# A change to a kernel

A Trainium2 kernel in raw Bass. Each change is traced through the code before it is run; then its result is given, and at the end why.

## The inputs

From the reference program:

~~~python
kernel_name = 'mk_gnn_preln_d1_gnn_r64_26ff06'
~~~

The reference program's inputs, by name, type and shape:

~~~text
x: float32 [100000, 64]
src: int32 [25000]
dst: int32 [25000]
edge_attr_4: float32 [25000, 4]
L0_gnn_deg_hist: float32 [11]
L0_gnn_weight: float32 [1, 64, 64]
L0_gnn_W_e: float32 [3, 64]
L0_gnn_b_e: float32 [64]
L0_gnn_W_pre: float32 [192, 64]
L0_gnn_b_pre: float32 [64]
L0_gnn_W_post: float32 [832, 64]
L0_gnn_b_post: float32 [64]
L0_gnn_W_ih: float32 [192, 64]
L0_gnn_W_hh: float32 [192, 64]
L0_gnn_b_ih: float32 [192]
L0_gnn_b_hh: float32 [192]
~~~

## The kernel

This version passes the check below. Parts that the changes do not touch are left out, as marked.

~~~python
import concourse.bass as bass
from concourse import mybir
from contextlib import ExitStack
NODES, C, EDGES = 100000, 64, 25000
P = 128
BLOCKS = 25
GROUPS = 32
ROWS = P * GROUPS
STRIDE = (NODES - ROWS) // (BLOCKS - 1)
CHUNKS = 4
GC = GROUPS // CHUNKS
TILES = 8
EB = P * TILES
HALF = EB // 2
TH = TILES // 2
ALL_TILES = BLOCKS * TILES
EDGES_PADDED = BLOCKS * EB
RC = EDGES_PADDED // P
OUT_OF_RANGE = 1 << 20
BIG = 1.5e38
EPS = 1e-5
PARTS = 3
AR = 5
KEEP_ROW = PARTS * PARTS * AR
PER_STEP = 28
assert STRIDE * (BLOCKS - 1) + ROWS == NODES and EDGES <= EDGES_PADDED
class At:
    def __init__(self, j, off):
        self.j, self.off = j, off
    def times(self, per, plus=0):
        c = per * self.off + plus
        return c if self.j is None else self.j * (2 * per) + c
    def pair(self, per):
        c = per * (self.off // 2 + 1)
        return c if self.j is None else self.j * per + c
    def next(self, n=1):
        return At(self.j, self.off + n)
    @property
    def par(self):
        return self.off % 2
def wait(e, sem, value):
    if isinstance(value, int) and value <= 0:
        return
    e.wait_ge(sem, value)
def gnn_kernel(nc, x, gidx, key_l, next_l, key_r, prev_r, key_b, attr_r, ew_l, ident, w_t, w_pre, w_post,
               wih_t, whh_t, we_t, b_pre, b_post, bih_c, bhh_c, bih_r, bhh_r, deg_hist, out):
    f32, bf16, i32 = mybir.dt.float32, mybir.dt.bfloat16, mybir.dt.int32
    ALU, ACT, AX = mybir.AluOpType, mybir.ActivationFunctionType, mybir.AxisListType.X
    ctx = ExitStack()
    with ctx:
        def sb(name, shape, dt=f32):
            return ctx.enter_context(nc.sbuf_tensor(name, shape, dt))
        def pb(name, shape):
            return ctx.enter_context(nc.psum_tensor(name, shape, f32))
        def sem(name):
            return ctx.enter_context(nc.semaphore(name))
        cnt_rows = nc.dram_tensor("cnt_rows", (P, RC), f32, kind="Internal").ap()
        keep_rows = nc.dram_tensor("keep_rows", (P, RC), bf16, kind="Internal").ap()
        attr_rows = nc.dram_tensor("attr_rows", (PARTS * AR, P, RC), bf16, kind="Internal").ap()
        wau_rows = nc.dram_tensor("wau_rows", (AR, PARTS, C), bf16, kind="Internal").ap()
        late_cell = nc.dram_tensor("late_cell", (BLOCKS, 1), i32, kind="Internal").ap()
        parked = nc.dram_tensor("parked", (BLOCKS, P, TILES * C), f32, kind="Internal").ap()
        bias_rows = nc.dram_tensor("bias_rows", (1, PARTS, 4 * C), bf16, kind="Internal").ap()
        GIDX = sb("GIDX", [P, ALL_TILES * 2], i32)
        SIDX = sb("SIDX", [P, ALL_TILES], i32)
        COEFS = sb("COEFS", [P, ALL_TILES, 4])
        ID = sb("ID", [P, P])
        DW = sb("DW", [P, 4, P])
        DB = sb("DB", [P, 4])
        QW = sb("QW", [P, P])
        WAUG = sb("WAUG", [P, P], bf16)
        SELK = sb("SELK", [P, P], bf16)
        OW1 = sb("OW1", [P, 3 * C])
        OW2 = sb("OW2", [P, 3 * C])
        SW = sb("SW", [P, 4 * C])
        SBIAS = sb("SBIAS", [P, 2, 4 * C], bf16)
        ONESB = sb("ONESB", [P, P], bf16)
        ATT = [sb(f"ATT{i}", [P, EB], bf16) for i in range(2)]
        X = [sb(f"X{i}", [P, GROUPS, C]) for i in range(2)]
        XN = [sb(f"XN{i}", [P, GROUPS, C]) for i in range(2)]
        SQ = sb("SQ", [P, GROUPS, C])
        HT = [sb(f"HT{i}", [P, 512]) for i in range(2)]
        SR = [sb(f"SR{i}", [P, 512]) for i in range(2)]
        SZ = [sb(f"SZ{i}", [P, 512]) for i in range(2)]
        T = sb("T", [P, 512])
        U = [sb(f"U{i}", [P, 512]) for i in range(2)]
        NN = [sb(f"NN{i}", [P, 512]) for i in range(2)]
        D = sb("D", [P, 512])
        Y = [sb(f"Y{i}", [P, 512]) for i in range(2)]
        SUM = sb("SUM", [P, GROUPS + 2 * TILES])
        MEAN = sb("MEAN", [P, GROUPS + 2 * TILES])
        SSQ = sb("SSQ", [P, GROUPS + 2 * TILES])
        VAR = sb("VAR", [P, GROUPS + 2 * TILES])
        RSTD = sb("RSTD", [P, GROUPS + 2 * TILES])
        IX = [sb(f"IX{i}", [P, 2 * TILES], i32) for i in range(2)]
        XG = [sb(f"XG{i}", [P, TILES, 2, C]) for i in range(2)]
        EC = sb("EC", [P, TILES, 2, C])
        ESQ = sb("ESQ", [P, TILES * 2, C])
        RW = sb("RW", [P, TILES, 2])
        V = sb("V", [P, TILES, 2 * C])
        HO = [sb(f"HO{i}", [P, TILES, 2 * C]) for i in range(2)]
        XD = [sb(f"XD{i}", [P, TILES, C]) for i in range(2)]
        COEF = [sb(f"COEF{i}", [P, TILES, 4]) for i in range(2)]
        VTS = sb("VTS", [P, EB])
        H = sb("H", [P, HALF])
        CAP = sb("CAP", [P, HALF])
        S = sb("S", [P, EB])
        MX = [sb(f"MX{i}", [P, EB]) for i in range(2)]
        MS = sb("MS", [P, TILES, 2 * C])
        M2 = sb("M2", [P, TILES, C])
        MST = sb("MST", [P, EB])
        T1 = sb("T1", [P, TH, 2 * C])
        OS = sb("OS", [P, TH, C])
        HOT = sb("HOT", [P, EB])
        RZ = sb("RZ", [P, TILES, 2 * C])
        TG = sb("TG", [P, TH, C])
        UG = sb("UG", [P, TILES, C])
        NG = sb("NG", [P, TILES, C])
        DG = sb("DG", [P, TILES, C])
        RES = [sb(f"RES{i}", [P, TILES, C]) for i in range(2)]
        SIX = [sb(f"SIX{i}", [P, TILES], i32) for i in range(2)]
        TIN = pb("TIN", [P, 512])
        TOUT = pb("TOUT", [P, 512])
        GATE = pb("GATE", [P, 4, 512])
        EP = pb("EP", [P, EB])
        EPT = EP[:, :].rearrange("p (t c) -> p t c", c=2 * C)
        EPW = EP[:, :].rearrange("p (t c) -> p t c", c=4 * C)
        KL = sb("KL", [P, ALL_TILES], i32)
        NL = sb("NL", [P, ALL_TILES], i32)
        KR = sb("KR", [P, RC], i32)
        PR = sb("PR", [P, RC], i32)
        spare = XN[1][:, :, :].rearrange("p g c -> p (g c)")
        AR_IN = spare[:, 0:4 * RC].rearrange("p (k c) -> p k c", k=4)
        EW = sb("EW", [P, ALL_TILES])
# ... lines 135 to 137 left out
        LATE = sb("LATE", [1, BLOCKS + 1], i32)
        LATEC = sb("LATEC", [BLOCKS, 4])
        LATEI = sb("LATEI", [BLOCKS, 1], i32)
        KB = SQ[0:BLOCKS, :, :].rearrange("p g c -> p (g c)")[:, 0:EB].bitcast(i32)
        KBF = SQ[0:BLOCKS, :, :].rearrange("p g c -> p (g c)")[:, EB:2 * EB]
        IDX = sb("IDX", [P, RC])
        KEEP = sb("KEEP", [P, RC], bf16)
        LOC = sb("LOC", [P, RC])
        CARRY = sb("CARRY", [1, P + 1])
        LAST = sb("LAST", [P, 1])
        CNT_R = sb("CNT_R", [P, RC])
        CNT_T = sb("CNT_T", [RC // 2, 2, P])
        AE = spare[:, 4 * RC:(4 + AR) * RC].rearrange("p (k c) -> p k c", k=AR)
        APART = X[1][:, :, :].rearrange("p g c -> p (g c)").bitcast(bf16)[:, 0:PARTS * AR * RC]\
            .rearrange("p (i k c) -> p i k c", i=PARTS, k=AR)
        ONE = sb("ONE", [P, 1])
        ZERO1 = sb("ZERO1", [P, 1])
        WT2 = sb("WT2", [C, 2, C])
        WPRE = sb("WPRE", [C, 3, C])
        WP0 = sb("WP0", [C, C])
        STDW = sb("STDW", [C, 3, C])
        WIHD = sb("WIHD", [C, 3, 2, C])
        WIH2 = sb("WIH2", [P, 3 * C])
        WHH2 = sb("WHH2", [P, 3 * C])
        WET = sb("WET", [C, 4])
        WAU = sb("WAU", [AR, C])
        WAUR = sb("WAUR", [AR, C])
        WAUP = sb("WAUP", [AR, PARTS, C], bf16)
        BPC = sb("BPC", [C, 1])
        BV = sb("BV", [C, 1])
        BIC = sb("BIC", [P, 3])
        BHC = sb("BHC", [P, 3])
        BIR = sb("BIR", [1, 3 * C])
        BHR = sb("BHR", [1, 3 * C])
        BROW = sb("BROW", [1, 4 * C])
        BRES = sb("BRES", [1, 4 * C])
        BPART = sb("BPART", [1, PARTS, 4 * C], bf16)
        DH = sb("DH", [P, 11])
        LDH = sb("LDH", [P, 11])
        AVG = sb("AVG", [P, 1])
        IAVG = sb("IAVG", [P, 1])
        LG = sb("LG", [P, ALL_TILES])
        ILG = sb("ILG", [P, ALL_TILES])
        NOEDGE = sb("NOEDGE", [P, 8])
        M1D = sb("M1D", [C, 2, C])
        names = """setup_loaded ident_loaded zeroed flags_made iota_made logs_ready split_saved split_loaded
# ... lines 184 to 187 left out
            vt_done vt_copied qk_done qk_evac scan_done st_done ms_read v_ready std_ready
            t2_done t2_copied o_done od_done t3_done t3_copied g_done sig_g gru_u tanh_g mix_done res_done
            gathered0 gathered1 scattered0 scattered1 late_made late_saved late_loaded any_late park_loaded park_index park_done gather_index scatter_index count_seen""".split()
        q = {n: sem(n) for n in names}
        x_loaded, stored, att_loaded, gathered, scattered = (
            [q[n + "0"], q[n + "1"]] for n in ("x_loaded", "stored", "att_loaded", "gathered", "scattered"))
        def rows(t, start):
            return t[bass.ds(start, ROWS), :].rearrange("(p g) c -> p g c", p=P)
# ... lines 196 to 213 left out
        SETUP_LOADS = 16 * len(loads)
        block = ctx.enter_context(nc.Block())
        def spread(ap, n):
            return ap.unsqueeze(len(ap.shape)).to_broadcast(list(ap.shape) + [n])
# ... lines 218 to 220 left out
        def _(sp):
# ... lines 222 to 257 left out
            def load_attributes(b):
                start = b.times(EB)
                start = start if isinstance(start, int) else sp.snap(start)
                wait(sp, q["qk_done"], b.next(-1).times(2))
                for j in range(PARTS):
                    sp.dma_start(ATT[b.par][j * PARTS * AR:(j + 1) * PARTS * AR, :], attr_flat[:, bass.ds(start, EB)])\
                        .then_inc(att_loaded[b.par], 16)
                sp.dma_start(ATT[b.par][KEEP_ROW:KEEP_ROW + 1, :], keep_flat[:, bass.ds(start, EB)])\
                    .then_inc(att_loaded[b.par], 16)
            load_attributes(At(None, 0))
            def step(i, more=True):
                here = i.times(STRIDE)
                here = here if isinstance(here, int) else sp.snap(here)
                if i.j is not None or i.off > 0:
                    sp.wait_ge(stored[1 - i.par], i.next(-1).pair(16))
                    sp.sem_inc(q["blocks_final"], 1)
                if more:
                    then = i.next().times(STRIDE)
                    then = then if isinstance(then, int) else sp.snap(then)
                    sp.dma_start(X[1 - i.par][:, :, :], rows(x, then)).then_inc(x_loaded[1 - i.par], 16)
                    load_attributes(i.next())
                sp.wait_ge(q["out_done"], i.times(CHUNKS, CHUNKS))
                sp.dma_start(rows(out, here), X[i.par][:, :, :]).then_inc(stored[i.par], 16)
# ... lines 281 to 289 left out
        def _(pool):
# ... lines 291 to 307 left out
                      allow_small_or_imprecise_dtypes=True).then_inc(q["iota_made"], 1)
            pool.wait_ge(q["setup_loaded"], SETUP_LOADS)
            pool.wait_ge(q["tables_ready"], 1)
            pool.wait_ge(q["any_late"], 1)
            bound = pool.to_reg(NODES - 1)
            any_late = pool.value_load(LATE[0:1, BLOCKS:BLOCKS + 1], min_val=0, max_val=1)
            def seen(sem, count):
                wait(pool, sem, count)
                pool.sem_inc(q["count_seen"], 1)
            def gather(b, part):
                if part == 0:
                    at = b.times(2 * TILES)
                    at = at if isinstance(at, int) else pool.snap(at)
                    pool.tensor_copy(IX[b.par][:, :], GIDX[:, bass.ds(at, 2 * TILES)]).then_inc(q["gather_index"], 1)
                    if b.j is not None or b.off > 1:
                        keep_x(b.next(-2))
                        seen(q["xd_kept"], b.times(1, -1))
                    seen(q["gather_index"], b.times(1, 1))
                for t in range(TH * part, TH * part + TH):
                    for w in range(2):
                        pool.indirect_dma_start(
                            XG[b.par][:, t, w, :], None, x,
                            bass.IndirectOffsetOnAxis(IX[b.par][:, 2 * t + w:2 * t + w + 1], 0),
                            bounds_check=bound, oob_is_err=False).then_inc(gathered[b.par], 16)
            def keep_x(b):
                pool.tensor_copy(XD[b.par][:, :, :], XG[b.par][:, :, 0, :]).then_inc(q["xd_kept"], 1)
            def centre_edges(b):
                seen(q["means_ready"], b.times(2, 1))
                wait_h = b.times(1)
                if not (isinstance(wait_h, int) and wait_h <= 0):
                    seen(q["h_kept"], wait_h)
                pool.tensor_tensor(EC[:, :, :, :].rearrange("p t w c -> p (t w) c"),
                                   XG[b.par][:, :, :, :].rearrange("p t w c -> p (t w) c"),
                                   spread(MEAN[:, E0:E1], C), ALU.subtract).then_inc(q["ec_ready"], 1)
            def centre_rows(b):
                seen(q["means_ready"], b.times(2, 2))
                wait_td = b.next(-1).times(CHUNKS)
                if not (isinstance(wait_td, int) and wait_td <= 0):
                    seen(q["td_done"], wait_td)
                pool.tensor_tensor(XN[b.par][:, :, :], X[b.par][:, :, :], spread(MEAN[:, 0:E0], C), ALU.subtract)\
                    .then_inc(q["xc_ready"], 1)
            def finish(b):
                if b.j is not None or b.off > 1:
                    seen(scattered[b.par], b.next(-2).pair(16 * TILES))
                seen(q["xd_kept"], b.times(1, 1))
                seen(q["mix_done"], b.times(1, 1))
                pool.tensor_tensor(RES[b.par][:, :, :], DG[:, :, :], XD[b.par][:, :, :], ALU.add)\
                    .then_inc(q["res_done"], 1)
            def scatter(b, last=False):
                at = b.times(TILES)
                at = at if isinstance(at, int) else pool.snap(at)
                pool.tensor_copy(SIX[b.par][:, :], SIDX[:, bass.ds(at, TILES)]).then_inc(q["scatter_index"], 1)
                seen(q["res_done"], b.times(1, 1))
                seen(q["scatter_index"], b.times(1, 1))
                seen(q["blocks_final"], BLOCKS if last else b.times(1, 2))
                send(b)
            def rows_to_out(index, results, done):
                for t in range(TILES):
                    pool.indirect_dma_start(
                        out, bass.IndirectOffsetOnAxis(index[:, t:t + 1], 0), results[:, t, :], None,
                        bounds_check=bound, oob_is_err=False).then_inc(done, 16)
            def send(b):
                number = b.times(1)
                number = number if isinstance(number, int) else pool.snap(number)
                with pool.If(any_late > 0):
                    for t in range(TILES):
                        pool.dma_start(parked[bass.ds(number, 1), :, C * t:C * t + C].rearrange("a p c -> p (a c)"),
                                       RES[b.par][:, t, :]).then_inc(scattered[b.par], 16)
                with pool.Else():
                    rows_to_out(SIX[b.par], RES[b.par], scattered[b.par])
            def step(i, rows=True, more=True, ends=True):
                if ends:
                    finish(i.next(-2))
                    scatter(i.next(-2))
                if more:
                    gather(i.next(2), 0)
                else:
                    keep_x(i)
                if rows:
                    centre_edges(i.next())
                    centre_rows(i.next())
                if more:
                    gather(i.next(2), 1)
            for b in range(2):
                for part in range(2):
                    gather(At(None, b), part)
                if b == 0:
                    centre_edges(At(None, 0))
                    centre_rows(At(None, 0))
            step(At(None, 0), ends=False)
            step(At(None, 1), ends=False)
            with pool.Fori(0, (BLOCKS - 5) // 2) as j:
                step(At(j, 2))
# ... lines 401 to 405 left out
            for b in range(BLOCKS - 3, BLOCKS):
                if b == BLOCKS - 1:
                    keep_x(At(None, b))
                    finish(At(None, b))
                scatter(At(None, b), last=True)
            for par in range(2):
                pool.wait_ge(scattered[par], 16 * TILES * ((BLOCKS + 1 - par) // 2))
# ... lines 413 to 428 left out
        def _(dve):
            done = [0]
            base = [At(None, 0), 0]
            def chained(ins):
                ins.then_inc(q["chain"], 1)
                done[0] += 1
            def settle():
                dve.wait_ge(q["chain"], base[0].times(PER_STEP, base[1] + done[0]))
            def link(ins):
                chained(ins)
                settle()
# ... lines 440 to 505 left out
            for i in range(PARTS):
                link(copy(WAUP[:, i, :], WAU[:, :] if i == 0 else WAUR[:, :]))
                if i < PARTS - 1:
                    link(tt(WAUR[:, :], WAU[:, :] if i == 0 else WAUR[:, :], WAUP[:, i, :], ALU.subtract))
            dve.sem_inc(q["flags_made"], 1)
            for i in range(PARTS):
                link(copy(BPART[:, i, :], BROW[:, :] if i == 0 else BRES[:, :]))
                if i < PARTS - 1:
                    link(tt(BRES[:, :], BROW[:, :] if i == 0 else BRES[:, :], BPART[:, i, :], ALU.subtract))
            dve.sem_inc(q["flags_made"], 1)
            dve.wait_ge(q["prep"], 4)
# ... lines 517 to 550 left out
            def edge_means(b):
                dve.wait_ge(gathered[b.par], b.pair(16 * 2 * TILES))
                xg = XG[b.par][:, :, :, :].rearrange("p t w c -> p (t w) c")
                link(dve.tensor_reduce(SUM[:, E0:E1], xg, AX, ALU.add))
                ts(MEAN[:, E0:E1], SUM[:, E0:E1], 1.0 / C, None, ALU.mult).then_inc(q["means_ready"], 1)
            def row_means(b):
                dve.wait_ge(x_loaded[b.par], b.pair(16))
                link(dve.tensor_reduce(SUM[:, 0:E0], X[b.par][:, :, :], AX, ALU.add))
                ts(MEAN[:, 0:E0], SUM[:, 0:E0], 1.0 / C, None, ALU.mult).then_inc(q["means_ready"], 1)
            def variance(b):
                dve.wait_ge(q["squares"], b.times(2, 1))
                dve.tensor_reduce(SSQ[:, E0:E1], ESQ[:, :, :], AX, ALU.add)
                dve.wait_ge(q["squares"], b.times(2, 2))
                link(dve.tensor_reduce(SSQ[:, 0:E0], SQ[:, :, :], AX, ALU.add))
                wait(dve, q["xn_done"], b.times(1))
                ts(VAR[:, :], SSQ[:, :], 1.0 / C, EPS, ALU.mult, ALU.add).then_inc(q["var_ready"], 1)
            def normalise(b):
                dve.wait_ge(q["sd_ready"], b.times(1, 1))
                link(dve.reciprocal(RSTD[:, :], VAR[:, :]))
                tt(XN[b.par][:, :, :], XN[b.par][:, :, :], spread(RSTD[:, 0:E0], C), ALU.mult).then_inc(q["xn_done"], 1)
            def weighted(b):
                at = b.times(TILES)
                at = at if isinstance(at, int) else dve.snap(at)
                link(ts(COEF[b.par][:, :, :], COEFS[:, bass.ds(at, TILES), :], 1.0, None, ALU.mult))
                rs = RSTD[:, E0:E1].rearrange("p (t w) -> p t w", w=2)
                link(tt(RW[:, :, :], rs, spread(COEF[b.par][:, :, 3], 2), ALU.mult))
                wait(dve, q["vt_done"], b.times(1))
                stt(V[:, :, :].rearrange("p t (w c) -> p t w c", w=2), EC[:, :, :, :], 0.0, spread(RW[:, :, :], C),
                    ALU.max, ALU.mult).then_inc(q["norm_done"], 1)
            def keep_h(b):
                stt(HO[b.par][:, :, 0:C], EC[:, :, 0, :], 0.0,
                    spread(RSTD[:, E0:E1].rearrange("p (t w) -> p t w", w=2)[:, :, 0], C), ALU.max, ALU.mult)\
                    .then_inc(q["h_kept"], 1)
            def gate_n(i, c):
                dve.wait_ge(q["sig_r"], i.times(CHUNKS, c + 1))
                dve.wait_ge(q["gates_done"], i.times(4 * CHUNKS, 4 * c + 3))
                link(stt(T[:, :], GATE[:, 2, :], DB[:, 2:3], SR[c % 2][:, :], ALU.add, ALU.mult))
                dve.wait_ge(q["gates_done"], i.times(4 * CHUNKS, 4 * c + 4))
                wait(dve, q["tanh_d"], i.times(CHUNKS, c - 1))
                tt(U[c % 2][:, :], T[:, :], GATE[:, 3, :], ALU.add).then_inc(q["t_u"], 1)
            def mix(i, c):
                dve.wait_ge(q["tanh_d"], i.times(CHUNKS, c + 1))
                link(tt(D[:, :], HT[c % 2][:, :], NN[c % 2][:, :], ALU.subtract))
                dve.wait_ge(q["sig_z"], i.times(CHUNKS, c + 1))
                link(tt(D[:, :], D[:, :], SZ[c % 2][:, :], ALU.mult))
                wait(dve, q["to_done"], i.times(CHUNKS, c - 1))
                tt(Y[c % 2][:, :], D[:, :], NN[c % 2][:, :], ALU.add).then_inc(q["y_ready"], 1)
            def add_x(i, c):
                dve.wait_ge(q["to_done"], i.times(CHUNKS, c + 1))
                xs = X[i.par][:, GC * c:GC * c + GC, :].rearrange("p g c -> p (g c)")
                tt(xs, xs, TOUT[:, :], ALU.add).then_inc(q["out_done"], 1)
            def scan(i, h):
                cols = slice(HALF * h, HALF * h + HALF)
                dve.wait_ge(q["qk_evac"], i.times(2, h + 1))
                wait(dve, q["st_done"], i.times(1))
                wait(dve, q["o_done"], i.next(-1).times(2))
                first = h == 0 and i.j is None and i.off == 0
                before = EB - 1 if h == 0 else HALF - 1
                s0 = 0.0 if first else S[:, before:before + 1]
                m0 = -BIG if first else MX[i.par if h else 1 - i.par][:, before:before + 1]
                dve.tensor_tensor_scan(S[:, cols], EP[:, HALF:EB], H[:, :], s0, ALU.mult, ALU.add)
                dve.tensor_tensor_scan(MX[i.par][:, cols], CAP[:, :], EP[:, 0:HALF], m0, ALU.min, ALU.max)\
                    .then_inc(q["scan_done"], 1)
            def moments(i):
                dve.wait_ge(q["st_done"], i.times(1, 1))
                wait(dve, q["t2_done"], i.times(1))
                tt(MS[:, :, :], EPT, spread(COEF[i.par][:, :, 0], P), ALU.mult).then_inc(q["ms_read"], 1)
                dve.wait_ge(q["ms_read"], i.times(1, 1))
                link(tt(M2[:, :, :], MS[:, :, 0:C], MS[:, :, 0:C], ALU.mult))
                link(tt(MS[:, :, C:P], MS[:, :, C:P], M2[:, :, :], ALU.subtract))
                ts(MS[:, :, C:P], MS[:, :, C:P], 0.0, EPS, ALU.max, ALU.add).then_inc(q["v_ready"], 1)
            def post(b, h):
                tiles = slice(TH * h, TH * h + TH)
                dve.wait_ge(q["o_done"], b.times(2, h + 1))
                t1 = T1[:, :, :].rearrange("p t (k c) -> p t k c", k=2)
                scalers = spread(COEF[b.par][:, tiles, 1:3], C)
                link(tt(t1, EPW[:, :, C:3 * C].rearrange("p t (k c) -> p t k c", k=2), scalers, ALU.mult))
                link(tt(OS[:, :, :], T1[:, :, 0:C], T1[:, :, C:P], ALU.add))
                tt(HO[b.par][:, tiles, C:P], OS[:, :, :], EPW[:, :, 0:C], ALU.add).then_inc(q["od_done"], 1)
            def edge_gate_n(b, h):
                tiles = slice(TH * h, TH * h + TH)
                dve.wait_ge(q["sig_g"], b.times(2, h + 1))
                link(tt(TG[:, :, :], EPW[:, :, 2 * C:3 * C], RZ[:, tiles, 0:C], ALU.mult))
                tt(UG[:, tiles, :], TG[:, :, :], EPW[:, :, 3 * C:4 * C], ALU.add).then_inc(q["gru_u"], 1)
            def edge_mix(b):
                dve.wait_ge(q["tanh_g"], b.times(2, 2))
                wait(dve, q["res_done"], b.times(1))
                link(tt(DG[:, :, :], HO[b.par][:, :, 0:C], NG[:, :, :], ALU.subtract))
                link(tt(DG[:, :, :], DG[:, :, :], RZ[:, :, C:P], ALU.mult))
                tt(DG[:, :, :], DG[:, :, :], NG[:, :, :], ALU.add).then_inc(q["mix_done"], 1)
            def step(i, new=True, old=True):
                p = i.next(-1)
                done[0] = 0
                gate_n(i, 0)
                scan(i, 0)
                mix(i, 0)
                if new:
                    edge_means(i.next())
                if old:
                    post(p, 0)
                gate_n(i, 1)
                add_x(i, 0)
                scan(i, 1)
                if new:
                    row_means(i.next())
                mix(i, 1)
                if old:
                    post(p, 1)
                gate_n(i, 2)
                add_x(i, 1)
                moments(i)
                mix(i, 2)
                gate_n(i, 3)
                add_x(i, 2)
                if old:
                    edge_gate_n(p, 0)
                if new:
                    variance(i.next())
                if old:
                    edge_gate_n(p, 1)
                mix(i, 3)
                if new:
                    normalise(i.next())
                    weighted(i.next())
                add_x(i, 3)
                if old:
                    edge_mix(p)
                if new:
                    keep_h(i.next())
            edge_means(At(None, 0))
            row_means(At(None, 0))
            variance(At(None, 0))
            normalise(At(None, 0))
            weighted(At(None, 0))
            keep_h(At(None, 0))
            base[1] = done[0]
            step(At(None, 0), old=False)
            at_one = base[1] + done[0]
            base[:] = [At(None, 1), at_one - PER_STEP]
# ... lines 690 to 695 left out
            base[0] = At(None, BLOCKS - 1)
            step(At(None, BLOCKS - 1), new=False)
            last = At(None, BLOCKS - 1)
            post(last, 0)
# ... lines 700 to 704 left out
        def _(act):
            def act_on(out_, in_, func, **kw):
                return act.activation(out_, in_, func, **kw)
# ... lines 708 to 713 left out
            def squares(b):
                act.wait_ge(q["ec_ready"], b.times(1, 1))
                wait(act, q["var_ready"], b.times(1))
                act_on(ESQ[:, :, :], EC[:, :, :, :].rearrange("p t w c -> p (t w) c"), ACT.Square)\
                    .then_inc(q["squares"], 1)
                act.wait_ge(q["xc_ready"], b.times(1, 1))
                act_on(SQ[:, :, :], XN[b.par][:, :, :], ACT.Square).then_inc(q["squares"], 1)
            def roots(i, new=True, cur=True):
                if cur:
                    act.wait_ge(q["v_ready"], i.times(1, 1))
                    act_on(MS[:, :, C:P], MS[:, :, C:P], ACT.Sqrt).then_inc(q["std_ready"], 1)
                if new:
                    b = i.next()
                    act.wait_ge(q["var_ready"], b.times(1, 1))
                    act_on(VAR[:, :], VAR[:, :], ACT.Sqrt).then_inc(q["sd_ready"], 1)
            def take_h(i, c):
                act.wait_ge(q["td_done"], i.times(CHUNKS, c + 1))
                wait(act, q["gates_done"], i.times(4 * CHUNKS, 4 * (c - 1)))
                wait(act, q["y_ready"], i.times(CHUNKS, c - 1))
                act_on(HT[c % 2][:, :], TIN[:, :], ACT.Relu).then_inc(q["td_copied"], 1)
            def gates_rz(i, c):
                act.wait_ge(q["gates_done"], i.times(4 * CHUNKS, 4 * c + 1))
                wait(act, q["t_u"], i.times(CHUNKS, c - 1))
                act_on(SR[c % 2][:, :], GATE[:, 0, :], ACT.Sigmoid, bias=DB[:, 0:1]).then_inc(q["sig_r"], 1)
                act.wait_ge(q["gates_done"], i.times(4 * CHUNKS, 4 * c + 2))
                wait(act, q["y_ready"], i.times(CHUNKS, c - 1))
                act_on(SZ[c % 2][:, :], GATE[:, 1, :], ACT.Sigmoid, bias=DB[:, 1:2]).then_inc(q["sig_z"], 1)
            def gate_n(i, c):
                act.wait_ge(q["t_u"], i.times(CHUNKS, c + 1))
                wait(act, q["y_ready"], i.times(CHUNKS, c - 1))
                act_on(NN[c % 2][:, :], U[c % 2][:, :], ACT.Tanh, bias=DB[:, 3:4]).then_inc(q["tanh_d"], 1)
            def messages(i, h):
                act.wait_ge(q["qk_done"], i.times(2, h + 1))
                wait(act, q["scan_done"], i.times(2, h))
                act_on(H[0:C, :], EP[0:C, 0:HALF], ACT.Copy)
                act_on(H[C:P, :], EP[C:P, 0:HALF], ACT.Square)
                act_on(CAP[:, :], EP[:, HALF:EB], ACT.Copy, scale=2 * BIG, bias=-BIG).then_inc(q["qk_evac"], 1)
            def edge_gates_rz(b, h):
                tiles = slice(TH * h, TH * h + TH)
                act.wait_ge(q["g_done"], b.times(2, h + 1))
                wait(act, q["mix_done"], b.times(1))
                act_on(RZ[:, tiles, :], EPW[:, :, 0:2 * C], ACT.Sigmoid).then_inc(q["sig_g"], 1)
            def edge_gate_n(b, h):
                tiles = slice(TH * h, TH * h + TH)
                act.wait_ge(q["gru_u"], b.times(2, h + 1))
                act_on(NG[:, tiles, :], UG[:, tiles, :], ACT.Tanh).then_inc(q["tanh_g"], 1)
            def take_v(i):
                act.wait_ge(q["vt_done"], i.times(1, 1))
                wait(act, q["qk_done"], i.times(2))
                act_on(VTS[:, :], EP[:, :], ACT.Copy).then_inc(q["vt_copied"], 1)
            def take_moments(b):
                act.wait_ge(q["t2_done"], b.times(1, 1))
                wait(act, q["o_done"], b.times(2))
                act_on(MST[:, :], EP[:, :], ACT.Copy).then_inc(q["t2_copied"], 1)
            def take_ho(b):
                act.wait_ge(q["t3_done"], b.times(1, 1))
                wait(act, q["g_done"], b.times(2))
                act_on(HOT[:, :], EP[:, :], ACT.Copy).then_inc(q["t3_copied"], 1)
            def start(i):
                take_h(i, 0)
                take_v(i)
                gates_rz(i, 0)
            def step(i, new=True, old=True):
                p = i.next(-1)
                take_h(i, 1)
                messages(i, 0)
                gate_n(i, 0)
                gates_rz(i, 1)
                take_h(i, 2)
                messages(i, 1)
                gate_n(i, 1)
                gates_rz(i, 2)
                take_h(i, 3)
                gate_n(i, 2)
                if new:
                    squares(i.next())
                gates_rz(i, 3)
                if old:
                    take_ho(p)
                gate_n(i, 3)
                if old:
                    edge_gates_rz(p, 0)
                    edge_gate_n(p, 0)
                    edge_gates_rz(p, 1)
                    edge_gate_n(p, 1)
                roots(i, new)
                take_moments(i)
                if new:
                    start(i.next())
            squares(At(None, 0))
            roots(At(None, -1), cur=False)
            start(At(None, 0))
            step(At(None, 0), old=False)
            step(At(None, 1))
            with act.Fori(0, (BLOCKS - 3) // 2) as j:
                step(At(j, 2))
                step(At(j, 3))
            last = At(None, BLOCKS - 1)
            step(last, new=False)
            take_ho(last)
            for h in range(2):
# ... lines 815 to 817 left out
        def _(pe):
# ... lines 819 to 844 left out
            pe.wait_ge(q["tables_ready"], 1)
            def rows_in(i, c):
                pe.wait_ge(q["xn_done"], i.times(1, 1))
                wait(pe, q["td_copied"], i.times(CHUNKS, c))
                for k in range(4):
                    g = GC * c + 2 * k
                    last = tr(TIN[:, P * k:P * k + P], XN[i.par][:, g:g + 2, :].rearrange("p g c -> p (g c)"), ID[:, :])
                last.then_inc(q["td_done"], 1)
            def gates(i, c):
                pe.wait_ge(q["td_copied"], i.times(CHUNKS, c + 1))
                for g, free in enumerate((q["sig_r"], q["sig_z"], q["t_u"], q["t_u"])):
                    wait(pe, free, i.times(CHUNKS, c))
                    mm(GATE[:, g, :], DW[:, g, :], HT[c % 2][:, :], start=True, stop=True).then_inc(q["gates_done"], 1)
            def rows_out(i, c):
                pe.wait_ge(q["y_ready"], i.times(CHUNKS, c + 1))
                wait(pe, q["out_done"], i.times(CHUNKS, c))
                for k in range(4):
                    last = tr(TOUT[:, P * k:P * k + P], Y[c % 2][:, P * k:P * k + P], ID[:, :])
                last.then_inc(q["to_done"], 1)
            def tiles_turned(of, done_):
                for t in range(TILES):
                    last = tr(EPT[:, t, :], of[:, t, :], ID[:, :])
                last.then_inc(done_, 1)
            def turn_moments(i):
                wait(pe, q["gru_u"], i.times(2))
                pe.wait_ge(q["std_ready"], i.times(1, 1))
                tiles_turned(MS, q["t2_done"])
            def turn_v(i):
                pe.wait_ge(q["norm_done"], i.times(1, 1))
                wait(pe, q["t2_copied"], i.times(1))
                tiles_turned(V, q["vt_done"])
            def messages(i, h):
                if h == 0:
                    pe.wait_ge(q["vt_copied"], i.times(1, 1))
                    pe.wait_ge(att_loaded[i.par], i.pair(16 * (PARTS + 1)))
                else:
                    wait(pe, q["od_done"], i.next(-1).times(2, 1))
                    pe.wait_ge(q["scan_done"], i.times(2, 1))
                cols = slice(HALF * h, HALF * h + HALF)
                att = ATT[i.par][:, cols]
                mm(EP[:, 0:HALF], QW[:, :], VTS[:, cols], start=True, stop=False)
                mm(EP[:, 0:HALF], WAUG[:, :], att, start=False, stop=True)
                mm(EP[:, HALF:EB], SELK[:, :], att, start=True, stop=True).then_inc(q["qk_done"], 1)
            def post(b, h, scans):
                pe.wait_ge(q["t2_copied"], b.times(1, 1))
                if scans is not None:
                    pe.wait_ge(q["scan_done"], scans.times(2, h + 1))
                elif h:
                    pe.wait_ge(q["od_done"], b.times(2, 1))
                for t in range(TH):
                    cols = slice(HALF * h + P * t, HALF * h + P * t + P)
                    mm(EPW[:, t, 0:3 * C], MST[:, cols], OW1[:, :], start=True, stop=False)
                    last = mm(EPW[:, t, 0:3 * C], MX[b.par][:, cols], OW2[:, :], start=False, stop=True)
                last.then_inc(q["o_done"], 1)
            def turn_sums(i):
                wait(pe, q["od_done"], i.times(2))
                pe.wait_ge(q["scan_done"], i.times(2, 2))
                for t in range(TILES):
                    last = tr(EPT[:, t, :], S[:, P * t:P * t + P], ID[:, :])
                last.then_inc(q["st_done"], 1)
            def turn_ho(b, sums):
                if sums is not None:
                    pe.wait_ge(q["ms_read"], sums.times(1, 1))
                pe.wait_ge(q["h_kept"], b.times(1, 1))
                pe.wait_ge(q["od_done"], b.times(2, 2))
                tiles_turned(HO[b.par], q["t3_done"])
            def edge_gates(b, h):
                pe.wait_ge(q["t3_copied"], b.times(1, 1))
                if h:
                    pe.wait_ge(q["gru_u"], b.times(2, 1))
                for a in range(2):
                    mm(EP[:, HALF * a:HALF * a + HALF], ONESB[:, :], SBIAS[:, :, :].rearrange("p a c -> p (a c)"),
                       start=True, stop=False, skip_group_check=True)
                    for t in (2 * a, 2 * a + 1):
                        cols = slice(HALF * h + P * t, HALF * h + P * t + P)
                        last = mm(EPW[:, t, :], HOT[:, cols], SW[:, :], start=False, stop=t % 2 == 1, skip_group_check=True)
                last.then_inc(q["g_done"], 1)
            def start(i):
                rows_in(i, 0)
                turn_v(i)
                gates(i, 0)
            def step(i, new=True, old=True):
                p = i.next(-1)
                rows_in(i, 1)
                messages(i, 0)
                gates(i, 1)
                rows_in(i, 2)
                if old:
                    post(p, 0, i)
                rows_out(i, 0)
                messages(i, 1)
                gates(i, 2)
                rows_in(i, 3)
                if old:
                    post(p, 1, i)
                rows_out(i, 1)
                turn_sums(i)
                gates(i, 3)
                if old:
                    turn_ho(p, i)
                    edge_gates(p, 0)
                rows_out(i, 2)
                if old:
                    edge_gates(p, 1)
                rows_out(i, 3)
                turn_moments(i)
                if new:
                    start(i.next())
            start(At(None, 0))
            step(At(None, 0), old=False)
            step(At(None, 1))
            with pe.Fori(0, (BLOCKS - 3) // 2) as j:
                step(At(j, 2))
                step(At(j, 3))
            last = At(None, BLOCKS - 1)
            step(last, new=False)
            post(last, 0, None)
            post(last, 1, None)
# ... lines 963 to 965 left out
def kernel(x, src, dst, edge_attr_4, L0_gnn_deg_hist, L0_gnn_weight, L0_gnn_W_e, L0_gnn_b_e, L0_gnn_W_pre, L0_gnn_b_pre,
# ... lines 967 to 972 left out
    def padded(a, value):
        return np.concatenate([a, np.full((pad,) + a.shape[1:], value, a.dtype)])
    def by_tile(a):
        return a.reshape(ALL_TILES, P).T
    key = padded(dst, NODES)
    ends = np.full(1, NODES, dst.dtype), np.full(1, -1, dst.dtype)
    gidx = np.stack([by_tile(padded(dst, 0)), by_tile(padded(src, 0))], axis=2).reshape(P, 2 * ALL_TILES)
    attr = padded(attr, 0)
    w_ih, w_hh = np.asarray(L0_gnn_W_ih), np.asarray(L0_gnn_W_hh)
    b_ih, b_hh = np.asarray(L0_gnn_b_ih), np.asarray(L0_gnn_b_hh)
    arrays = {
        "x": x, "gidx": gidx, "key_l": by_tile(key), "next_l": by_tile(np.concatenate([key[1:], ends[0]])),
        "key_r": key.reshape(P, RC), "prev_r": np.concatenate([ends[1], key[:-1]]).reshape(P, RC),
        "key_b": key.reshape(BLOCKS, EB), "attr_r": attr.T.reshape(4, P, RC).transpose(1, 0, 2),
        "ew_l": by_tile(attr[:, 3]), "ident": np.eye(P, dtype=np.float32),
# ... lines 988 to 996 left out
    args = {k: nc.dram_tensor("in_" + k, v.shape, mybir.dt.from_np(v.dtype), kind="ExternalInput").ap()
            for k, v in arrays.items()}
    out = nc.dram_tensor("out", (NODES, C), mybir.dt.float32, kind="ExternalOutput").ap()
# ... lines 1000 to 1003 left out
~~~

## The check

Each version is built for the chip and then run in the instruction-level simulator with its race detector on. The run must end, and the outputs must be finite and agree with the reference within bounds. A version can fail by a data race, a semaphore race, a deadlock, NaN or inf, wrong values, a read of memory that it has not written, or a refusal by the build. The simulator fills memory that was never written with NaN and refuses most reads of bytes that still belong to an earlier tile.

## Change 1, to the kernel above

~~~diff
--- before.py
+++ after.py
@@ -314,6 +314,7 @@
             def seen(sem, count):
                 wait(pool, sem, count)
                 pool.sem_inc(q["count_seen"], 1)
+            FIRST = 6
             def gather(b, part):
                 if part == 0:
                     at = b.times(2 * TILES)
@@ -323,7 +324,7 @@
                         keep_x(b.next(-2))
                         seen(q["xd_kept"], b.times(1, -1))
                     seen(q["gather_index"], b.times(1, 1))
-                for t in range(TH * part, TH * part + TH):
+                for t in range(TILES)[:FIRST] if part == 0 else range(TILES)[FIRST:]:
                     for w in range(2):
                         pool.indirect_dma_start(
                             XG[b.par][:, t, w, :], None, x,
@@ -378,7 +379,6 @@
             def step(i, rows=True, more=True, ends=True):
                 if ends:
                     finish(i.next(-2))
-                    scatter(i.next(-2))
                 if more:
                     gather(i.next(2), 0)
                 else:
@@ -386,6 +386,8 @@
                 if rows:
                     centre_edges(i.next())
                     centre_rows(i.next())
+                if ends:
+                    scatter(i.next(-2))
                 if more:
                     gather(i.next(2), 1)
             for b in range(2):
@@ -650,28 +652,29 @@
                     post(p, 0)
                 gate_n(i, 1)
                 add_x(i, 0)
+                if new:
+                    row_means(i.next())
                 scan(i, 1)
-                if new:
-                    row_means(i.next())
                 mix(i, 1)
                 if old:
                     post(p, 1)
                 gate_n(i, 2)
                 add_x(i, 1)
                 moments(i)
+                if new:
+                    variance(i.next())
                 mix(i, 2)
                 gate_n(i, 3)
+                if new:
+                    normalise(i.next())
                 add_x(i, 2)
                 if old:
                     edge_gate_n(p, 0)
                 if new:
-                    variance(i.next())
+                    weighted(i.next())
+                mix(i, 3)
                 if old:
                     edge_gate_n(p, 1)
-                mix(i, 3)
-                if new:
-                    normalise(i.next())
-                    weighted(i.next())
                 add_x(i, 3)
                 if old:
                     edge_mix(p)
@@ -769,10 +772,6 @@
                 act.wait_ge(q["t3_done"], b.times(1, 1))
                 wait(act, q["g_done"], b.times(2))
                 act_on(HOT[:, :], EP[:, :], ACT.Copy).then_inc(q["t3_copied"], 1)
-            def start(i):
-                take_h(i, 0)
-                take_v(i)
-                gates_rz(i, 0)
             def step(i, new=True, old=True):
                 p = i.next(-1)
                 take_h(i, 1)
@@ -787,22 +786,28 @@
                 gate_n(i, 2)
                 if new:
                     squares(i.next())
+                if old:
+                    take_ho(p)
+                roots(i, new)
                 gates_rz(i, 3)
-                if old:
-                    take_ho(p)
+                take_moments(i)
                 gate_n(i, 3)
                 if old:
                     edge_gates_rz(p, 0)
                     edge_gate_n(p, 0)
+                if new:
+                    take_h(i.next(), 0)
+                if old:
                     edge_gates_rz(p, 1)
                     edge_gate_n(p, 1)
-                roots(i, new)
-                take_moments(i)
-                if new:
-                    start(i.next())
+                if new:
+                    gates_rz(i.next(), 0)
+                    take_v(i.next())
             squares(At(None, 0))
             roots(At(None, -1), cur=False)
-            start(At(None, 0))
+            take_h(At(None, 0), 0)
+            gates_rz(At(None, 0), 0)
+            take_v(At(None, 0))
             step(At(None, 0), old=False)
             step(At(None, 1))
             with act.Fori(0, (BLOCKS - 3) // 2) as j:
@@ -866,12 +871,13 @@
                     last = tr(EPT[:, t, :], of[:, t, :], ID[:, :])
                 last.then_inc(done_, 1)
             def turn_moments(i):
-                wait(pe, q["gru_u"], i.times(2))
+                wait(pe, q["t3_copied"], i.times(1))
                 pe.wait_ge(q["std_ready"], i.times(1, 1))
                 tiles_turned(MS, q["t2_done"])
             def turn_v(i):
                 pe.wait_ge(q["norm_done"], i.times(1, 1))
                 wait(pe, q["t2_copied"], i.times(1))
+                wait(pe, q["gru_u"], i.next(-1).times(2))
                 tiles_turned(V, q["vt_done"])
             def messages(i, h):
                 if h == 0:
@@ -891,6 +897,8 @@
                     pe.wait_ge(q["scan_done"], scans.times(2, h + 1))
                 elif h:
                     pe.wait_ge(q["od_done"], b.times(2, 1))
+                else:
+                    pe.wait_ge(q["gru_u"], b.times(2))
                 for t in range(TH):
                     cols = slice(HALF * h + P * t, HALF * h + P * t + P)
                     mm(EPW[:, t, 0:3 * C], MST[:, cols], OW1[:, :], start=True, stop=False)
@@ -910,6 +918,8 @@
                 tiles_turned(HO[b.par], q["t3_done"])
             def edge_gates(b, h):
                 pe.wait_ge(q["t3_copied"], b.times(1, 1))
+                if h == 0 and not (b.j is None and b.off == BLOCKS - 1):
+                    pe.wait_ge(q["t2_copied"], b.times(1, 2))
                 if h:
                     pe.wait_ge(q["gru_u"], b.times(2, 1))
                 for a in range(2):
@@ -919,10 +929,6 @@
                         cols = slice(HALF * h + P * t, HALF * h + P * t + P)
                         last = mm(EPW[:, t, :], HOT[:, cols], SW[:, :], start=False, stop=t % 2 == 1, skip_group_check=True)
                 last.then_inc(q["g_done"], 1)
-            def start(i):
-                rows_in(i, 0)
-                turn_v(i)
-                gates(i, 0)
             def step(i, new=True, old=True):
                 p = i.next(-1)
                 rows_in(i, 1)
@@ -942,15 +948,21 @@
                 gates(i, 3)
                 if old:
                     turn_ho(p, i)
+                rows_out(i, 2)
+                turn_moments(i)
+                if old:
                     edge_gates(p, 0)
-                rows_out(i, 2)
+                if new:
+                    rows_in(i.next(), 0)
+                    gates(i.next(), 0)
                 if old:
                     edge_gates(p, 1)
                 rows_out(i, 3)
-                turn_moments(i)
-                if new:
-                    start(i.next())
-            start(At(None, 0))
+                if new:
+                    turn_v(i.next())
+            rows_in(At(None, 0), 0)
+            gates(At(None, 0), 0)
+            turn_v(At(None, 0))
             step(At(None, 0), old=False)
             step(At(None, 1))
             with pe.Fori(0, (BLOCKS - 3) // 2) as j:
~~~

### Trace

1. The hunks in order.
- Pool `gather`: `FIRST = 6`; part 0 issues tiles 0..5, part 1 tiles 6..7 (XG, IX, `gathered`).
- Pool `step`: `scatter(i-2)` moves from before `gather(.,0)` to after `centre_rows` (SIX, RES, `scattered`, `blocks_final`).
- DVE `step`: `row_means` before `scan(i,1)`; `variance` after `moments`; `normalise` before `add_x(i,2)`; `weighted` after `edge_gate_n(p,0)`; `mix(i,3)` before `edge_gate_n(p,1)`.
- ACT: `start` dissolved; `take_ho`, `roots`, `take_moments` earlier; `take_h(i+1,0)` between the two edge-gate halves; `take_v` last.
- PE `turn_moments`: `gru_u` wait becomes `t3_copied`; `turn_v` gains a `gru_u` wait.
- PE `post` without scans gains a `gru_u` wait for h=0; `edge_gates` h=0 gains a `t2_copied` wait.
- PE `step`: `rows_out(i,2)`, `turn_moments`, `edge_gates(p,0)`, `rows_in/gates(i+1,0)`, `edge_gates(p,1)`, `rows_out(i,3)`, `turn_v(i+1)`.

2. Gather counts. Part 0 issues 6·2 DMAs and part 1 issues 2·2, 16 in all, each adding 16. `edge_means` waits `b.pair(16 * 2 * TILES)`, that is 256 for the first block of a parity. The counts agree. Part 0 overwrites more of XG early; its old reader `keep_x` is closed by `seen(q["xd_kept"], b.times(1, -1))`. The centring and means of block b-2 precede that in Pool order and through `means_ready`.

3. Scatter move. Can SIX be overwritten while its old DMAs read it? `finish(i-2)` still runs earlier in the step and sees `scattered` for block i-4. Can Pool block? `scatter(i-2)` needs `blocks_final` at i, raised by SP after block i-1 is stored, which needs only step i-1's `add_x(.,3)`. The centring of i+1 no longer stands behind it, and `edge_mix(p)` needs from Pool only `res_done` at i-1, raised by `finish(i-2)`. No cycle follows.

4. EP is the risky resource, two banks shared by every edge stage. Writers in step i: `messages(i,0)`, `post(p,0)`, `messages(i,1)`, `post(p,1)`, `turn_sums`, `turn_ho(p)`, `turn_moments(i)`, `edge_gates(p,0)`, `edge_gates(p,1)`, `turn_v(i+1)`. The first six keep their order and waits.

5. `turn_moments(i)` now overwrites the turned HO. Its reader is ACT `take_ho(p)`, whose `t3_copied` reaches p+1 = i. The line `wait(pe, q["t3_copied"], i.times(1))` asks for exactly i. The earlier EP reader, DVE `moments(i)`, is closed by `turn_ho`'s `ms_read` wait, and `std_ready` follows it too. At i=0 the value is 0, there is no `turn_ho`, and `std_ready` alone closes it.

6. `edge_gates(p,0)` overwrites the turned moments. The reader `take_moments(i)` raises `t2_copied` to i+1; the line asks `b.times(1, 2)` with b=i-1, again i+1. For i=24, p=23, the wait is 25, which step 24 gives. Only b=24 is exempt, and no later moments exist there.

7. `edge_gates(p,1)` waits `gru_u` 2p+1; the DVE `edge_gate_n` that raises it waited on `sig_g`, so both readers of half 0 are done. `turn_v(i+1)` waits `i.next(-1).times(2)`, here 2i = 2p+2, both halves. For blocks 0 and 1 the value is not positive and no edge gates have run. The last block has no following `turn_v`; `post(last,0,None)` therefore waits `gru_u` 48, the total through block 23. EP is ordered throughout.

8. Deadlock, a middle step, up to the moments. PE reaches `turn_sums` using DVE `scan`, `post` and mixes 0 and 1, all in DVE's order before `moments`. `row_means` before `scan(i,1)` needs only SP's load, which follows the store of i-1. ACT before `squares` needs `t_u` through c=2; DVE raises that before `moments`. `squares` needs Pool's centring, which needs `means_ready`, `h_kept` i+1 (last step) and `td_done` 4i. So `variance` advances.

9. Second half. ACT `take_ho(p)` needs `turn_ho`, whose predecessor `gates(i,3)` needs `take_h(i,3)` and c=2 frees: available. `roots` needs `v_ready` and `var_ready`, both raised without later ACT work. `gates_rz(i,3)` follows. `take_moments` needs PE `rows_out(i,2)`, hence `mix(i,2)`, which needs `tanh_d` 4i+3: ACT's `gate_n(i,2)` came earlier. DVE `gate_n(i,3)` needs `sig_r` 4i+4, given before `take_moments`; `normalise` needs `sd_ready`, given by `roots`. Does `add_x(i,2)` hang? It needs `rows_out(i,2)` only. No.

10. End of step. `edge_gates(p,0)` leads to ACT `edge_gates_rz(p,0)`, DVE `edge_gate_n(p,0)`, ACT tanh. `rows_in(i+1,0)` needs `xn_done` i+2 from the earlier `normalise`. `take_h(i+1,0)` then lets PE pass `gates(i+1,0)`: its frees are `sig_r`, `sig_z`, `t_u` 4i+4, all earlier. PE then issues `edge_gates(p,1)`; ACT and DVE follow. `mix(i,3)` sits before DVE's second edge gate and needs only `tanh_d`/`sig_z` 4i+4. `rows_out(i,3)`, `turn_v`, `gates_rz(i+1,0)`, `take_v` close in that order. Step 0 drops the old parts without dropping a needed increment; step 24 drops the new ones.

11. Buffers touched by hoisting. HT[0] in `take_h(i+1,0)`: waits `gates_done` 16i+12 and `y_ready` 4i+3 cover `gates(i,2)` and `mix(i,2)`. SR[0] and SZ[0] have the same c-1 counts. TIN is closed by `td_copied` 4i+4. MST: `o_done` 2i covers `post(p,1)`. V: `vt_done` i+1. COEF of parity p is last read by `post(p,1)`, earlier on DVE. VAR and RSTD: the `xn_done` wait and the chained `reciprocal` stand; `keep_h(i)` read RSTD in the step before. HO of p's parity is read by `edge_mix(p)` before `keep_h(i+1)` rewrites it, and PE's `turn_ho(p)` has finished through `t3_done`.

12. Same-engine reads. The Trainium skill's VectorE page warns that the drain does not make a read-after-write safe, so each moved DVE routine needs its own waits. They move whole, `link` included; `weighted` reads RSTD after the linked `reciprocal`. The link total per step is unchanged by reordering, so `PER_STEP` 28 still fits, and `settle` counts in the new order.

13. The PSUM page of the Trainium skill says any two engines on one bank and quadrant collide; GATE is rewritten only after its four frees, TOUT after `out_done`, EP per steps 5 to 7. Some tail lines (401-405, 690-695, 815-817, 963-965) are left out and are unchanged by the diff.

14. Weighing. No unordered access and no cycle was found. The riskiest new access is `turn_moments` and `edge_gates` exchanging places in EP; `wait(pe, q["t3_copied"], i.times(1))` and `pe.wait_ge(q["t2_copied"], b.times(1, 2))` close it. The forecast is a pass, with the unseen tails as residual risk.

Verdict before the run: it passes the check (chance of passing: 88 in 100).

### Result

The version failed with a data race.

~~~text
RaceCondition: Single-core race (core 0)
WRITE(XD0) without proper synchronization with prior op READ(XD0) which is Pool instruction #96, but this WRITE is only synchronized with Pool instructions through #91.
Prior Instruction I-384 :  PL TensorTensor out=[dt.float32@RES0_set:[[512, 128], [1, 512]]] in=[dt.float32@DG_set:[[512, 128], [1, 512]], dt.float32@XD0_set:[[512, 128], [1, 512]]] op=AluOpType.add  update:S[res_done]++1
Current Instruction I-394 :  PL TensorCopy out=[dt.float32@XD0_set:[[512, 128], [1, 512]]] in=[dt.float32@XG0_set:[[1024, 128], [128, 8], [1, 64]]]  update:S[xd_kept]++1
~~~

## Trying a fix

The prior READ of XD0, Pool #96, is the add of `finish`; the current WRITE, synchronized only through #91, is `keep_x`. In `step(At(j, 2))` at j=0, `finish(i.next(-2))` adds DG and XD0 for block 0, then `gather(i.next(2), 0)` calls `keep_x(b.next(-2))`, which writes XD0 for block 2. Before the change `scatter(i.next(-2))` stood between them, and its `seen(q["res_done"], b.times(1, 1))` ordered the two. Moving that call below `centre_rows` set the race off. The `else` branch's `keep_x(i)` has the same slip. A repair can see `res_done` at i-1 before either. One wait directly after `finish` serves both branches and leaves the scatter in its new place; the final loop's `keep_x` already follows `scatter` of block 22.

~~~diff
--- before.py
+++ after.py
@@ -380,4 +380,5 @@
                 if ends:
                     finish(i.next(-2))
+                    seen(q["res_done"], i.next(-2).times(1, 1))
                 if more:
                     gather(i.next(2), 0)
~~~

The wait asks for the increment that the add just issued by `finish` raises, so XD is read before `keep_x` writes it, in both branches. That add already has its own waits behind it, so no cycle is added; `count_seen` gains one increment a step, and no printed line waits on it. The chief risk is a second race among the moved DVE, ACT and PE routines that this early stop hid; their printed waits appear to close them. Chance of passing: 85 in 100.

The patched version passed the check.

The check found no second race or deadlock behind the first; the patched version was not run on a chip. The patch cures the fault under the checker's rule and keeps the late `scatter`. The index copy in `gather`, which needs no such wait, stands behind it again. "one increment a step" is too wide: steps with `ends=False` add none. The call that takes the `else` branch and the `finish` of block 22 are in lines left out (401 to 405), so what the try says of them is inferred.

## Why change 1 failed

The deciding rule comes from the message: the checker wants a completion wait even between two Pool instructions, here a read and a later overwrite of one buffer. Before the change that wait was the one on `res_done` inside `scatter`, which protected XD only by where `scatter` stood.

On a chip the Trainium skill's GPSIMD page has each core begin an instruction after finishing its own share of the one before. Both operands cover 128 partitions of the same tensor, so the same core reads and rewrites each slice; by that account only the checker objects. Chip not run.

The trace in hindsight. Step 3 went wrong. It asked "Can SIX be overwritten while its old DMAs read it?", then turned to deadlock, and of the waits that left with `scatter` it examined only `blocks_final`. Step 1 likewise gave that hunk "(SIX, RES, `scattered`, `blocks_final`)", without `res_done` or XD. Step 2 treated `keep_x` only as a reader of XG; that it writes `XD[b.par]` was not checked.

Step 14's "No unordered access" is therefore false under the checker's rule. Step 10's "needs only" for `mix(i,3)` leaves out its wait on `to_done` 4i+2, which `rows_out(i,1)` raises earlier; no fault came of it. Step 2's "in Pool order" for the centring holds: the centring stands before the `keep_x` copy whose completion the cited `xd_kept` wait asks for. The recounted values in steps 2, 5, 6 and 7 (256, i, i+1, 48) hold, and EP was not the fault: the patched version passes with those lines as they were.

To carry over. When a routine is moved past others on one queue, list each wait inside it and find which buffer reuse between the old and new place relied on that wait. Under this checker that includes a read followed by an overwrite on Pool itself.
